# A change to a kernel

A Trainium2 kernel in raw Bass. Each change is traced through the code before it is run; then its result is given, and at the end why.

## The inputs

From the reference program:

~~~python
kernel_name = 'mk_metaformer_d2_conv_nhwc768_r2_d189d4'
~~~

The reference program's inputs, by name, type and shape:

~~~text
x: float32 [1, 32, 32, 384]
L0_conv_qkv_w: float32 [384, 1152]
L0_conv_qkv_b: float32 [1152]
L0_conv_proj_w: float32 [384, 384]
L0_conv_proj_b: float32 [384]
L0_conv_rel_pos_h: float32 [63, 32]
L0_conv_rel_pos_w: float32 [63, 32]
L0_ffn_Wr: float32 [384, 8]
L0_ffn_br: float32 [8]
L0_ffn_Wgu: float32 [8, 384, 768]
L0_ffn_bgu: float32 [8, 768]
L0_ffn_Wd: float32 [8, 384, 384]
L0_ffn_bd: float32 [8, 384]
L1_conv_w_qkv: float32 [640, 384]
L1_conv_w_out: float32 [384, 384]
L1_ffn_Wg_s: float32 [1, 384, 768]
L1_ffn_Wu_s: float32 [1, 384, 768]
L1_ffn_Wd_s: float32 [1, 768, 384]
L1_ffn_Wg_r: float32 [8, 384, 768]
L1_ffn_Wu_r: float32 [8, 384, 768]
L1_ffn_Wd_r: float32 [8, 768, 384]
L1_ffn_W_router: float32 [384, 8]
L1_ffn_expert_bias: float32 [8]
~~~

## The kernel

This version passes the check below. Parts that the changes do not touch are left out, as marked.

~~~python
from contextlib import ExitStack
import concourse.bass as bass
from concourse import mybir
F32 = mybir.dt.float32
F32R = mybir.dt.float32r
I32 = mybir.dt.int32
U32 = mybir.dt.uint32
ACT = mybir.ActivationFunctionType
ALU = mybir.AluOpType
AX = mybir.AxisListType
P = 128
GRID = 32
T = GRID * GRID
NT = T // P
C = 384
KC = C // P
D = 32
G = P // D
QK_SCALE = D ** -0.5
REL_SCALE = D ** 0.5
BANK = 512
HALF = T // BANK
WIN = 7
MASKED = -float(2 ** 100)
E = 8
TOP = 2
ALPHA, LIMIT = 1.702, 7.0
ROUTED_BLOCKS = (TOP * T + E * (P - 1)) // P
REL = 2 * GRID - 1
class Steps:
    def __init__(self, eng, sem):
        self.eng, self.sem, self.n, self.off = eng, sem, 0, None
    def value(self):
        return self.n if self.off is None else self.off + self.n
    def wait(self, ins):
        self.n += 1
        ins.then_inc(self.sem, 1)
        self.eng.wait_ge(self.sem, self.value())
    def enter(self, turn, per_turn):
        self.first, self.per = self.n, per_turn
        self.off = turn * per_turn
    def leave(self, turns):
        assert self.n - self.first == self.per
        self.off = None
        self.n = self.first + self.per * turns
class Moe:
    def __init__(self, layer, inner, slots):
        self.layer, self.I, self.slots = layer, inner, slots
        self.IC = inner // P
        self.blocks = ROUTED_BLOCKS
        self.blocks_before = layer * ROUTED_BLOCKS
def build(nc, x, qkv_w, qk_b, v_b, proj_w, proj_b, rel_both, Wr0, br0, Wgu0, bgu0, Wd0, bd0,
# ... lines 53 to 56 left out
    def sb(name, shape, dt=F32):
        size = 2 if dt == mybir.dt.bfloat16 else 4
        for n in shape[1:]:
            size *= n
        t = nc.alloc_sbuf_tensor_at(name, shape, dt, offset=base[0])
        base[0] += size + (-size) % 64
        top[0] = max(top[0], base[0])
        return t
    moes = [Moe(0, 384, 4), Moe(1, 768, 2)]
    with ctx:
        def sem(name):
            return ctx.enter_context(nc.semaphore(name))
        X = sb("X", [P, NT, C])
# ... lines 70 to 75 left out
        ident = sb("ident", [P, P])
        before = sb("before", [P, P])
# ... lines 78 to 119 left out
        V = sb("V", [P, NT, C])
# ... lines 121 to 126 left out
        STACK = 4 * G * T
        def at(name, shape, offset, dt=F32):
            size = 4
            for n in shape[1:]:
                size *= n
            assert arena + offset + size <= nc.sbuf_usable_end, (name, arena + offset + size, nc.sbuf_usable_end)
            return nc.alloc_sbuf_tensor_at(name, shape, dt, offset=arena + offset)
        Q_HI, Q_LO, RH_HI, RH_LO, RW_HI, RW_LO = range(6)
        parts0 = at("parts0", [P, KC, 6, T], 0, F32R)
        PARTS = 4 * KC * 6 * T
        QA = [[at("QA00", [P, G, T], PARTS, F32R), at("QA01", [P, G, T], 0, F32R)]]
        KS = [[at("KS00", [P, G, T], PARTS + STACK, F32R), at("KS01", [P, G, T], STACK, F32R)]]
        QB = [[at("QB00", [P, G, T], PARTS + 2 * STACK, F32R), at("QB01", [P, G, T], 2 * STACK, F32R)]]
# ... lines 140 to 180 left out
        base[0] = shared_base
        got = nc.alloc_sbuf_tensor_at("got", [P, 4, TOP, C], F32, offset=shared_base)
        xb = sb("xb", [P, 4, C])
        xbT = sb("xbT", [P, 2, KC, P])
        yb = sb("yb", [P, 2, C])
        assert base[0] <= arena, (base[0], arena)
        PS = ctx.enter_context(nc.psum_tensor("PS", [P, 8, BANK], F32))
        xs = nc.dram_tensor("block_rows_in", [ROUTED_BLOCKS * P, C], F32, kind="Internal").ap()
        ys = nc.dram_tensor("block_rows_out", [ROUTED_BLOCKS * P, C], F32, kind="Internal").ap()
        key_rows = [nc.dram_tensor(f"key_rows{n}", [2 * D, T], F32, kind="Internal").ap() for n in range(2)]
        zero_rows = nc.dram_tensor("zero_rows", [2 * D, T], F32, kind="Internal").ap()
        mask_rows = nc.dram_tensor("mask_rows", [2 * D, T], F32, kind="Internal").ap()
        part_rows = nc.dram_tensor("part_rows", [KC, 6, P, T], F32, kind="Internal").ap()
        k_rows = nc.dram_tensor("k_rows", [KC, 2, P, T], F32, kind="Internal").ap()
        x_in = [sem(f"x_in{n}") for n in range(4)]
        const_in = sem("const_in")
        ident_ready = sem("ident_ready")
# ... lines 198 to 210 left out
        pool_step = sem("pool_step")
        var_ready = sem("var_ready")
        std_ready = sem("std_ready")
        xn_ready = sem("xn_ready")
        xT_psum = sem("xT_psum")
# ... lines 216 to 235 left out
        added_dve = sem("added_dve")
        added_pool = sem("added_pool")
        sums_psum = sem("sums_psum")
        weighted_copied = sem("weighted_copied")
        sums_copied = sem("sums_copied")
        inverted = sem("inverted")
        normalised = sem("normalised")
        proj_psum = sem("proj_psum")
        proj_dve = sem("proj_dve")
        xs_zeroed = sem("xs_zeroed")
        zero_ready = sem("zero_ready")
        logits_psum = sem("logits_psum")
        logits_act = sem("logits_act")
        route_psum = sem("route_psum")
        gap_ready = sem("gap_ready")
        exp_gap = sem("exp_gap")
        picked_ready = sem("picked_ready")
        rank_psum = sem("rank_psum")
        rows_ready = sem("rows_ready")
        tables_ready = sem("tables_ready")
        scattered = sem("scattered")
        shared_in = sem("shared_in")
        xn_hi_ready = sem("xn_hi_ready")
        xn_lo_ready = sem("xn_lo_ready")
        gu_hi_ready = sem("gu_hi_ready")
        gu_lo_ready = sem("gu_lo_ready")
        shared_psum = sem("shared_psum")
        shared_silu = sem("shared_silu")
        shared_hid = sem("shared_hid")
        shared_y = sem("shared_y")
        shared_added = sem("shared_added")
        w_in = sem("w_in")
        xb_in = [sem(f"xb_in{n}") for n in range(4)]
        bT_psum = sem("bT_psum")
        bT_act = sem("bT_act")
        gu_psum = sem("gu_psum")
        gate_act = sem("gate_act")
        pre_dve = sem("pre_dve")
        hid_done = sem("hid_done")
        hT_psum = sem("hT_psum")
        hT_copied = sem("hT_copied")
        y_psum = sem("y_psum")
        y_dve = sem("y_dve")
        y_stored = [sem("y_stored0"), sem("y_stored1")]
        got_in = [sem(f"got_in{n}") for n in range(4)]
        added = sem("added")
        out_done = sem("out_done")
        block = ctx.enter_context(nc.Block())
        A_DMAS = [[17, 7, 6], [10, 9, 8]]
        B_DMAS = [[16, 4, 4], [5, 5, 4]]
        W_LOAD = [16 * 4, 16 * 3]
        W_BEFORE = [0, E * W_LOAD[0]]
        PARTS_STORED = KC - 1
        K_DMAS = 2 * G
        def placed(dmas, layer, c):
            return 16 * sum(dmas[la][ch] for la in range(2) for ch in range(KC)
                            if (la, ch) <= (layer, c) and ch % 2 == c % 2)
        JOBS = [2 * KC * HALF + 16, (KC + 1) * HALF]
        def jobs(layer):
            if layer == 0:
                first = [("q", c, half) for half in range(HALF) for c in range(KC)]
                rel = [("relh", n, 0) for n in range(8)] + [("relw", n, 0) for n in range(8)]
                k = [("k", c, half) for c in range(KC) for half in range(HALF)]
                every = first + k[:HALF] + rel + k[HALF:]
            else:
                every = [("k", 0, 0), ("q", 0, 0), ("q", 1, 0), ("q", 2, 0),
                         ("k", 0, 1), ("q", 0, 1), ("q", 1, 1), ("q", 2, 1)]
            assert len(every) == JOBS[layer]
            return every
        EARLY_JOBS = [KC, KC + 1]
        LATE_JOBS = JOBS[0] - 2 * HALF
        def job_bank(layer, n):
            if layer == 0 and n >= LATE_JOBS:
                return 6 + n % 2
            return (n + 6) % 8
        def job_number(layer, kind, a):
            last = max(n for n, j in enumerate(jobs(layer)) if j[0] == kind and j[1] <= a)
            return JOBS[0] * layer + last + 1
        def q_part(layer, c, lo):
            return parts0[:, c, Q_LO if lo else Q_HI] if layer == 0 else q_part1[:, c, 1 if lo else 0]
        def k_part(layer, c, lo):
            return k_part0[:, c % 2, 1 if lo else 0] if layer == 0 else k_part1[:, 1 if lo else 0]
        def units(layer):
            out = []
            for half in range(HALF):
                for kt in range(NT):
                    lo, hi = (0, NT - 1) if layer == 0 else (kt - 1, kt + 1)
                    lo, hi = max(lo, 4 * half), min(hi, 4 * half + 3)
                    if lo <= hi:
                        out.append((half, kt, (lo - 4 * half) * P, (hi + 1 - 4 * half) * P))
            return out
        def rel_views(kind, lo, a, bank):
            src = PS[:, bank, 0:4 * KC * GRID].rearrange("p (r c n) -> p c r n", r=4, c=KC)
            if kind == "relh":
                return parts0[:, :, RH_LO if lo else RH_HI, a * P:(a + 1) * P].rearrange("p c (r n) -> p c r n", r=4), src
            return parts0[:, :, RW_LO if lo else RW_HI, :].rearrange("p c (n r) -> p c r n", r=GRID)[:, :, 4 * a:4 * a + 4, :], src
        U = [len(units(0)), len(units(1))]
        PV_BEFORE = [0, KC * U[0]]
        TILES = G * NT // HALF
        BLOCKS = KC * HALF
        def pieces(hb):
            return TILES * HALF if 0 < hb < BLOCKS else TILES
        def max_before(hb):
            return sum(pieces(n) for n in range(hb))
        TAIL_CUTS = 4
        SUMS_AT = [2, 0]
        TILE_UNITS = [6, 3]
        ROWS_AT = [6, 3]
        def keys_of(layer, qt):
            return (0, T) if layer == 0 else (max(qt - 1, 0) * P, min(qt + 2, NT) * P)
        def pieces_at(hb, v):
            n, count = TILE_UNITS[hb // BLOCKS], pieces(hb)
            return range(count * v // n, count * (v + 1) // n) if v < n else range(0)
        def exp_tile(layer, c, u):
            n = (U[0] * c + u) % 3 if layer == 0 else u % 2
            return expS2[:, :, :] if n == 2 else expS[:, 2 * n:2 * n + 2, :]
        def norm_buffers(hb):
            return (sum_exp2, weighted_exp2) if hb < BLOCKS and hb % 2 else (sum_exp, weighted_exp)
        PER_HALF = U[0] // HALF
        def adds_of(hb):
            return PER_HALF - 1 if hb < BLOCKS - 1 else PER_HALF - 2
        def adds_through(hb, v):
            return sum(adds_of(n) for n in range(hb)) + min(max(v, 1), adds_of(hb))
        def dve_heads(hb):
            return 1 if hb < BLOCKS - 1 else 2
        def normalised_before(hb):
            return (BLOCKS - 1 + TAIL_CUTS) * (hb // BLOCKS) + hb % BLOCKS
        def tile_of(hb, j):
            return hb // HALF % KC, j // (NT // HALF), hb % HALF * (NT // HALF) + j % (NT // HALF)
        def piece_place(hb, i):
            if hb % BLOCKS == 0:
                return i, 0, T, 2 * (i % 3)
            if hb < BLOCKS:
                return i // HALF, i % HALF * BANK, (i % HALF + 1) * BANK, 4 + i % 2
            return i, 0, T, 4 + i % 2
        FIRST, TURNS = 2, (ROUTED_BLOCKS - 2 - 3) // 4
        LAST = FIRST + 4 * TURNS
        def all_blocks(eng, step):
            for b in range(FIRST):
                step(b, b % 4, 4)
            with eng.Fori(0, TURNS) as i:
                for n in range(4):
                    step(i * 4 + (FIRST + n), (FIRST + n) % 4, 4)
            for b in range(LAST, ROUTED_BLOCKS):
                step(b, b % 4, ROUTED_BLOCKS - 1 - b)
        def evacuated(eng, layer, n):
            eng.wait_ge(job_dve, JOBS[0] * layer + n + 1)
        def chunk_of(w, f):
            return w[:, :, :].rearrange("p k (u n) -> p k u n", u=2)[:, :, :, f * P:(f + 1) * P]
        def flat(bank, banks):
            return PS[:, bank:bank + banks, :].rearrange("p b n -> p (b n)")
        @block.sync
        def _(sp):
            x_view = x.rearrange("(t p) c -> p t c", p=P)
            for n in range(4):
                sp.dma_start(X[:, 2 * n:2 * n + 2, :], x_view[:, 2 * n:2 * n + 2, :]).then_inc(x_in[n], 16)
            wqkv_view = qkv_w.rearrange("(k p) n -> p k n", p=P)
            sp.dma_start(Wqkv[0][:, :, 0:C], wqkv_view[:, :, 0:C]).then_inc(wq_in[0], 16)
# ... lines 394 to 404 left out
            sp.dma_start(xs.rearrange("(b p) c -> p b c", p=P),
                         zero_src[:, :].rearrange("p (a c) -> p a c", a=1).broadcast_to([P, ROUTED_BLOCKS, C])).then_inc(xs_zeroed, 16)
            placing = {}
            def place(dst, src, done):
                sp.dma_start(dst.bitcast(F32), src).then_inc(done, 16)
                placing[done.name] = placing.get(done.name, 0) + 1
            def place_heads(dst, rows, c, kind, done):
                order = "(g p) t -> p g t" if kind == "qk" else "(p g) t -> p g t"
                place(dst, rows.rearrange(order, g=G), done)
            def place_direct(dst, src, kind, done):
                for g in range(G):
                    rows = src[D * g:D * g + D] if kind == "qk" else src[g:P:G]
                    place(dst[:, g, :], rows.bitcast(F32), done)
            def place_same(dst, rows, done):
                place(dst, rows.rearrange("p (a t) -> p a t", a=1).broadcast_to([rows.shape[0], G, T]), done)
            def check(done, dmas):
                assert placing.pop(done.name) == dmas, (done.name, dmas)
# ... lines 422 to 437 left out
            def store_parts(c):
                sp.dma_start(part_rows[c].rearrange("n p t -> p n t"), parts0[:, c].bitcast(F32)).then_inc(parts_stored, 16)
            def store_k(c):
                sp.dma_start(k_rows[c].rearrange("n p t -> p n t"), k_part0[:, c % 2].bitcast(F32)).then_inc(k_stored, 16)
            def routed(layer):
                m = moes[layer]
                def load(b, place):
                    sp.dma_start(xb[:, place, :], xs[bass.ds(b * P, P), :]).then_inc(xb_in[place], 16)
                def step(b, place, more):
                    if more >= 4:
                        sp.wait_ge(bT_psum, b + (m.blocks_before + 1))
                        load(b + 4, place)
                    sp.wait_ge(y_dve, b + (m.blocks_before + 1))
                    sp.dma_start(ys[bass.ds(b * P, P), :], yb[:, place % 2, :]).then_inc(y_stored[place % 2], 16)
                sp.wait_ge(scattered, 16 * TOP * NT * (layer + 1))
                for b in range(4):
                    load(b, b)
# ... lines 455 to 508 left out
            def stack_direct(c):
                s = c % 2
                for lo in (0, D * 3):
                    place_direct(QA[1][s][lo:lo + D], q_part(1, c, False), "qk", a_in[s])
                place_direct(QB[1][s][0:D], q_part(1, c, True), "qk", b_in[s])
# ... lines 514 to 534 left out
        def _(pool):
            st = Steps(pool, pool_step)
            st.wait(pool.memset(ident[:, :], 0.0))
            st.wait(pool.affine_select(out=ident[:, :], in_=ident[:, :], compare_op=ALU.not_equal, fill=1.0,
                                       base=0, pattern=[[-1, P]], channel_multiplier=1))
            pool.sem_inc(ident_ready, 1)
# ... lines 541 to 572 left out
            for lo, hi, start, slope in ((0, 3, 0, 0), (3, 28, 0, 1), (28, 32, 25, 0)):
                n = hi - lo
                for rows, by_row in ((slice(D, 2 * D), True), (slice(2 * D, 3 * D), False)):
# ... lines 576 to 579 left out
                    st.wait(pool.affine_select(out=view, in_=view, compare_op=ALU.is_ge, fill=MASKED,
                                               base=start + WIN - 1 - (GRID - 1), pattern=pat(slope),
                                               channel_multiplier=1))
            pool.sem_inc(pool_const, 1)
            for layer in range(2):
                if layer == 0:
# ... lines 586 to 593 left out
                if layer:
                    pool.wait_ge(job_dve, job_number(1, "k", 0))
                    for dst, src in ((KS[1][0][0:D], k_part(1, 0, False)), (KS[1][0][3 * D:P], k_part(1, 0, True))):
                        for g in range(G):
                            pool.dma_start(dst[:, g, :].bitcast(F32), src[D * g:D * g + D].bitcast(F32)).then_inc(k_in[1], 16)
# ... lines 599 to 618 left out
                def normalise(hb, cuts):
                    n = BANK // cuts
                    sums, weighted = norm_buffers(hb)
                    pool.wait_ge(weighted_copied, hb + 1)
                    for i in range(cuts):
                        pool.wait_ge(inverted, normalised_before(hb) + i + 1)
                        at_half = hb % HALF * BANK + i * n
                        pool.tensor_tensor(attT[:, hb // HALF % KC, at_half:at_half + n], weighted[:, i * n:(i + 1) * n],
                                           sums[:, i * n:(i + 1) * n], ALU.mult).then_inc(normalised, 1)
# ... lines 628 to 636 left out
                def load_weights(gate_up, down, dst_gu, dst_d, done):
                    for n, src in enumerate(gate_up):
                        width = 2 * m.I // len(gate_up)
                        pool.dma_start(dst_gu[:, :, n * width:(n + 1) * width],
                                       src.rearrange("(k p) n -> p k n", p=P)).then_inc(done, 16)
                    pool.dma_start(dst_d, down.rearrange("(k p) n -> p k n", p=P)).then_inc(done, 16)
                def expert(e, slot):
                    one = lambda w: w[bass.ds(e, 1)].rearrange("a k n -> (a k) n")
                    gate_up, down = ([Wg_r, Wu_r], Wd_r) if layer else ([Wgu0], Wd0)
                    load_weights([one(w) for w in gate_up], one(down), Wgu[layer][:, slot], Wd[layer][:, slot], w_in)
                    if layer == 0:
                        pool.dma_start(bgu[:, slot, :], bgu0[bass.ds(e, 1)].rearrange("a n -> (a n)").partition_broadcast(P)).then_inc(w_in, 16)
                        pool.dma_start(bd[:, slot, :], bd0[bass.ds(e, 1)].rearrange("a n -> (a n)").partition_broadcast(P)).then_inc(w_in, 16)
                if layer:
                    load_weights([Wg_s, Wu_s], Wd_s, shared_gu[:, :, :], shared_d[:, :, :], shared_in)
                early = 1 if layer else m.slots
                for q in range(early):
                    if q:
                        pool.wait_ge(w_in, W_BEFORE[layer] + q * W_LOAD[layer])
                    expert(q, q)
                if layer:
                    for f in range(m.IC):
                        pool.wait_ge(gu_hi_ready, f + 1)
                        pool.tensor_tensor(chunk_of(gu_lo, f), chunk_of(shared_gu, f), chunk_of(gu_hi, f).bitcast(F32),
                                           ALU.subtract).then_inc(gu_lo_ready, 1)
                pool.wait_ge(rows_ready, layer + 1)
                if layer == 0:
                    pool.wait_ge(xs_zeroed, 16)
                for k in range(TOP):
                    for t in range(NT):
                        pool.indirect_dma_start(
                            xs[:, :], bass.IndirectOffsetOnAxis(ap=row_i[:, k, t:t + 1], axis=0),
                            Xn[:, t, :], None).then_inc(scattered, 16)
                for q in range(early, m.slots):
                    pool.wait_ge(w_in, W_BEFORE[layer] + q * W_LOAD[layer])
                    pool.wait_ge(shared_psum, HALF * m.IC)
                    expert(q, q)
                pool.wait_ge(tables_ready, layer + 1)
                with pool.Fori(m.slots, E) as q:
                    done = pool.value_load(end_i[layer][0:1, bass.ds(q, 1)], min_val=1, max_val=m.blocks)
                    pool.wait_ge(w_in, (q * W_LOAD[layer] + W_BEFORE[layer]))
                    pool.wait_ge(y_dve, done + m.blocks_before)
                    expert(q, q % m.slots)
                for par in range(2):
                    pool.wait_ge(y_stored[par], 16 * (layer + 1) * ((m.blocks + 1 - par) // 2))
                for t in range(NT):
                    if t >= 4 or layer:
                        pool.wait_ge(added, NT * layer + max(t - 3, 0))
                    for k in range(TOP):
                        pool.indirect_dma_start(
                            got[:, t % 4, k, :], None, ys[:, :],
                            bass.IndirectOffsetOnAxis(ap=row_i[:, k, t:t + 1], axis=0)).then_inc(got_in[t % 4], 16)
        @block.scalar
        def _(act):
            def ln_and_transposes(n):
                def root(half):
                    act.wait_ge(var_ready, 2 * n + half + 1)
                    tiles = slice(NT // 2 * half, NT // 2 * (half + 1))
                    act.activation(std[:, tiles], var_eps[:, tiles], ACT.Sqrt).then_inc(std_ready, 1)
                def copy(half, kc):
                    act.wait_ge(xT_psum, 6 * n + 3 * half + kc + 1)
                    act.activation(XnT[:, kc, half * BANK:(half + 1) * BANK], PS[:, 3 * half + kc, :],
                                   ACT.Copy).then_inc(xT_act, 1)
# ... lines 700 to 707 left out
            for layer in range(2):
# ... lines 709 to 711 left out
                for n, (kind, a, b) in enumerate(jobs(layer)):
                    act.wait_ge(job_psum, JOBS[0] * layer + n + 1)
                    bank = job_bank(layer, n)
                    cols = slice(b * BANK, (b + 1) * BANK)
                    if kind == "q":
                        if layer == 0:
                            act.activation(q32[:, a, cols], PS[:, bank, :], ACT.Identity, bias=qk_bias[:, a:a + 1])
                            act.activation(q_part(0, a, False)[:, cols], PS[:, bank, :], ACT.Identity,
                                           bias=qk_bias[:, a:a + 1]).then_inc(hi_act, 1)
                        else:
                            act.activation(q_part(1, a, False)[:, cols], PS[:, bank, :], ACT.Copy).then_inc(hi_act, 1)
                        continue
                    if kind == "k":
                        if layer == 0:
                            if a == 2:
                                act.wait_ge(k_in[0], 16 * K_DMAS)
                            act.activation(k_part(0, a, False)[:, cols], PS[:, bank, :], ACT.Identity,
                                           bias=qk_bias[:, KC + a:KC + a + 1]).then_inc(hi_act, 1)
                        else:
                            act.activation(k_part(1, a, False)[:, cols], PS[:, bank, :], ACT.Copy).then_inc(hi_act, 1)
                        continue
                    dst, src = rel_views(kind, False, a, bank)
                    act.activation(dst, src, ACT.Copy).then_inc(hi_act, 1)
                base = PV_BEFORE[layer]
                def copy_rows(c, half, pair):
                    hb = BLOCKS * layer + HALF * c + half
                    if pair == 0:
                        act.wait_ge(nmax_psum, hb + 1)
                        act.wait_ge(b_in[c % 2], placed(B_DMAS, layer, c))
                    rows = 1 if layer == 0 else D
                    for g in (2 * pair, 2 * pair + 1):
                        last = act.activation(QB[layer][c % 2][D:D + rows, g, half * BANK:(half + 1) * BANK],
                                              PS[D * g:D * g + rows, 4, :], ACT.Copy)
                    last.then_inc(nmax_act, 1)
# ... lines 746 to 763 left out
                def buffers_free(hb):
                    kept = 2 if layer == 0 else 1
                    if hb >= kept:
                        act.wait_ge(normalised, normalised_before(hb - kept + 1))
                def copy_weighted(hb):
                    c, half = hb // HALF % KC, hb % HALF
                    act.wait_ge(pv_done, base + U[layer] * c + U[layer] // 2 * (half + 1))
                    buffers_free(hb)
                    act.activation(norm_buffers(hb)[1][:, :], PS[:, 6, :], ACT.Copy).then_inc(weighted_copied, 1)
                def copy_sums(hb):
                    act.wait_ge(sums_psum, hb + 1)
                    buffers_free(hb)
                    act.activation(norm_buffers(hb)[0][:, :], PS[:, 7, :], ACT.Copy).then_inc(sums_copied, 1)
# ... lines 777 to 799 left out
                def round_weights(chunks):
                    act.wait_ge(shared_in, 16 * 3)
                    for f in chunks:
                        act.activation(chunk_of(gu_hi, f), chunk_of(shared_gu, f), ACT.Copy).then_inc(gu_hi_ready, 1)
# ... lines 804 to 830 left out
                def copy_xT(b, par):
                    act.wait_ge(bT_psum, b + (o + 1))
                    if not (isinstance(b, int) and b < 2):
                        act.wait_ge(gu_psum, b + (o - 1))
                    act.activation(xbT[:, par].rearrange("p k n -> p (k n)"), PS[:, 6, 0:C], ACT.Copy).then_inc(bT_act, 1)
                def gate(b, par):
                    if layer:
                        act.wait_ge(gu_psum, b + (o + 1))
                    else:
                        act.wait_ge(pre_dve, b + 1)
                    if not (isinstance(b, int) and b < 2):
                        act.wait_ge(hid_done, b + (o - 1))
                    if layer:
                        act.activation(gated[layer][:, par, 0:m.I], flat(3 * par, 3)[:, 0:m.I], ACT.Silu).then_inc(gate_act, 1)
                    else:
                        act.activation(gated[layer][:, par, 0:m.I], pre[:, par, 0:m.I], ACT.Sigmoid, scale=ALPHA).then_inc(gate_act, 1)
                def copy_hT(b, par):
                    act.wait_ge(hT_psum, b + (o + 1))
                    if not (isinstance(b, int) and b < 2):
                        act.wait_ge(y_psum, b + (o - 1))
                    act.activation(hidT[layer][:, par, 0:3].rearrange("p k n -> p (k n)"),
                                   PS[:, 3 * par, 0:3 * P], ACT.Copy).then_inc(hT_copied, 1)
                def step(b, place, more):
                    par = place % 2
                    copy_hT(b, par)
                    if more >= 2:
                        copy_xT(b + 2, par)
                    if more >= 1:
                        gate(b + 1, 1 - par)
# ... lines 860 to 864 left out
        def _(dve):
            st = Steps(dve, dve_step)
            def normalise(n, half, eps):
                tiles = range(NT // 2 * half, NT // 2 * (half + 1))
                ts = slice(tiles[0], tiles[-1] + 1)
                for t in tiles:
                    last = dve.bn_aggr(mv[:, t, :], stats[:, t, :])
                st.wait(last)
                dve.tensor_scalar(var_eps[:, ts], mv[:, ts, 1], eps, None, ALU.add).then_inc(var_ready, 1)
                dve.wait_ge(std_ready, 2 * n + half + 1)
                st.wait(dve.reciprocal(rstd[:, ts], std[:, ts]))
                for t in tiles:
                    dve.tensor_scalar(Xn[:, t, :], X[:, t, :], mv[:, t, 0:1], rstd[:, t:t + 1],
                                      ALU.subtract, ALU.mult).then_inc(xn_ready, 1)
            def copy_transposes(n):
                for kc in (1, 2):
                    dve.wait_ge(xT_psum, 6 * n + 3 + kc + 1)
                    dve.tensor_copy(XnT[:, kc, BANK:2 * BANK], PS[:, 3 + kc, :]).then_inc(xT_dve, 1)
            def statistics(t, sem, count):
                dve.wait_ge(sem, count)
                last = dve.bn_stats(stats[:, t, :], X[:, t, :])
                if t % (NT // 2) == NT // 2 - 1:
                    st.wait(last)
            for layer in range(2):
# ... lines 889 to 911 left out
                def maxima(hb, some):
                    for i in some:
# ... lines 914 to 923 left out
                        dve.tensor_reduce(dst, src, axis=AX.XY if hb == 0 else AX.X,
                                          op=ALU.max, negate=True).then_inc(max_done, 1)
                def merge(hb):
                    c, half = hb // HALF % KC, hb % HALF
                    dst = nmax[:, c, :].rearrange("p (g h n) -> p g h n", g=G, h=HALF)[:, :, half, :]
                    dve.wait_ge(max_done, max_before(hb + 1))
                    dve.tensor_tensor(dst, nmax_part[:, 0], nmax_part[:, 1], ALU.min).then_inc(max_merged, 1)
                def reciprocals(hb, cuts):
                    dve.wait_ge(sums_copied, hb + 1)
                    n, sums = BANK // cuts, norm_buffers(hb)[0]
                    for i in range(cuts):
                        dve.reciprocal(sums[:, i * n:(i + 1) * n], sums[:, i * n:(i + 1) * n]).then_inc(inverted, 1)
# ... lines 936 to 1003 left out
                count = PS[:, 7, NT * E:2 * NT * E].rearrange("p (t e) -> p t e", e=E)
                st.wait(dve.tensor_copy(tile_cum[0][:, :, :], count))
                for r, shift in enumerate((1, 2, 4)):
                    src, dst = tile_cum[r], tile_cum[r + 1]
# ... lines 1008 to 1025 left out
                st.wait(dve.tensor_reduce(row_f[:, :, :], place_k[:, :, :, :], axis=AX.X, op=ALU.add))
                dve.tensor_copy(row_i[:, :, :], row_f[:, :, :]).then_inc(rows_ready, 1)
                nr = ROUTED_BLOCKS
                st.wait(dve.tensor_tensor(blk_ge[:, 0:nr], iota_blk[:, 0:nr].rearrange("p (b a) -> p b a", a=1).broadcast_to([P, nr, E]),
# ... lines 1030 to 1033 left out
                st.wait(dve.tensor_copy(ord_i[layer][:, 0:nr], ord_f[:, 0:nr]))
                dve.sem_inc(tables_ready, 1)
                o = m.blocks_before
                if layer:
# ... lines 1038 to 1042 left out
                def copy_hT(b, par):
                    dve.wait_ge(hT_psum, b + (o + 1))
                    if not (isinstance(b, int) and b < 2):
                        dve.wait_ge(y_psum, b + (o - 1))
                    dve.tensor_copy(hidT[layer][:, par, 3:6].rearrange("p k n -> p (k n)"),
                                    PS[:, 3 * par + 1, 0:3 * P]).then_inc(hT_copied, 1)
                def hidden(b, par):
                    I = m.I
# ... lines 1051 to 1071 left out
                def stored_before(b, par):
                    return b * 8 + (layer * 16 * ((m.blocks + 1 - par) // 2) - 8 * par)
                def copy_y(b, par):
                    if layer == 0:
                        q = dve.value_load(ord_i[layer][0:1, bass.ds(b, 1)], min_val=0, max_val=E - 1)
                    dve.wait_ge(y_psum, b + (o + 1))
                    if layer or not (isinstance(b, int) and b < 2):
                        dve.wait_ge(y_stored[par], stored_before(b, par))
                    if layer:
                        dve.tensor_copy(yb[:, par, :], PS[:, 7, 0:C]).then_inc(y_dve, 1)
                    else:
                        dve.tensor_tensor(yb[:, par, :], PS[:, 7, 0:C],
                                          bd[:, bass.ds(q % m.slots, 1), :].rearrange("p a n -> p (a n)"), ALU.add).then_inc(y_dve, 1)
                def step(b, place, more):
                    par = place % 2
                    if layer:
                        copy_hT(b, par)
                    if more >= 1:
                        hidden(b + 1, 1 - par)
                    copy_y(b, par)
# ... lines 1092 to 1099 left out
                if layer == 0:
                    st.leave(TURNS)
                for b in range(LAST, m.blocks):
                    step(b, b % 4, m.blocks - 1 - b)
                for t in range(NT):
                    if layer:
                        dve.wait_ge(shared_y, t + 1)
                        dve.tensor_tensor(X[:, t, :], X[:, t, :], PS[:, 3 + t % 3, 0:C], ALU.add).then_inc(shared_added, 1)
                        dve.wait_ge(shared_added, t + 1)
                    dve.wait_ge(got_in[t % 4], 64 * layer + 32 * (t // 4 + 1))
                    st.wait(dve.scalar_tensor_tensor(X[:, t, :], got[:, t % 4, 0, :], weight[:, 0, t:t + 1], X[:, t, :],
                                                     ALU.mult, ALU.add))
                    dve.scalar_tensor_tensor(X[:, t, :], got[:, t % 4, 1, :], weight[:, 1, t:t + 1], X[:, t, :],
                                             ALU.mult, ALU.add).then_inc(added, 1)
                    if layer == 0:
                        statistics(t, added, t + 1)
                        if t % (NT // 2) == NT // 2 - 1:
                            normalise(2, t // (NT // 2), 1e-6)
        @block.tensor
        def _(pe):
            pe.wait_ge(ident_ready, 1)
            def run_jobs(layer, first, end):
                pe.wait_ge(wq_in[layer], 16)
                for n, (kind, a, b) in list(enumerate(jobs(layer)))[first:end]:
                    bank = job_bank(layer, n)
                    if layer == 0 and n >= LATE_JOBS + 2:
                        evacuated(pe, layer, n - 2)
                    elif n >= 8:
                        evacuated(pe, layer, n - 8)
                    if kind in ("q", "k"):
                        if layer == 0 and kind == "k" and (a, b) == (0, 0):
                            pe.wait_ge(wk_in, 16)
                        col = (0 if kind == "q" else C) + a * P
                        for kc in range(KC):
                            last = pe.matmul(PS[:, bank, :], Wqkv[layer][:, kc, col:col + P], XnT[:, kc, b * BANK:(b + 1) * BANK],
                                             start=kc == 0, stop=kc == KC - 1)
                    else:
                        if a == 0 and kind == "relh":
                            evacuated(pe, layer, HALF * KC - 1)
                            pe.wait_ge(rel_ready, 1)
                        for r in range(4):
                            i = 4 * a + r
                            rhs = (q32[:, :, i * GRID:(i + 1) * GRID] if kind == "relh" else
                                   q32[:, :, :].rearrange("p c (h w) -> p c h w", w=GRID)[:, :, :, i])
                            table = rel_diff[:, i] if kind == "relh" else relw_bd[:, i:i + GRID, :]
                            last = pe.matmul(PS[:, bank, r * KC * GRID:(r + 1) * KC * GRID].rearrange("p (c n) -> p c n", c=KC),
                                             table.rearrange("p j g -> p (j g)"), rhs, start=r == 0, stop=r == 3, skip_group_check=True)
                    last.then_inc(job_psum, 1)
            def transposes(n):
                layer = n // 2
                for half in range(HALF):
                    if n % 2:
                        pe.wait_ge(proj_dve, NT * layer + 3 * (half + 1))
                    for kc in range(KC):
                        for t in range(4 * half, 4 * half + 4):
                            pe.wait_ge(xn_ready, NT * n + t + 1)
                            last = pe.transpose(PS[:, 3 * half + kc, (t % 4) * P:(t % 4 + 1) * P], Xn[:, t, kc * P:(kc + 1) * P], ident[:, :])
                        last.then_inc(xT_psum, 1)
                    pe.wait_ge(xT_act, 4 * n + 3 + half)
                    if half:
                        pe.wait_ge(xT_dve, 2 * (n + 1))
                    if n % 2:
                        pe.wait_ge(const_in, 16 * 4)
                        pe.wait_ge(proj_dve, NT * layer + 7 + half)
                        for kc in range(KC):
                            last = pe.matmul(PS[0:E, 6 + half, :], router_w[:, layer, kc, :], XnT[:, kc, half * BANK:(half + 1) * BANK],
                                             start=kc == 0, stop=kc == KC - 1)
                        last.then_inc(logits_psum, 1)
                    elif half == 0:
                        run_jobs(layer, 0, EARLY_JOBS[layer])
            for layer in range(2):
                transposes(2 * layer)
                run_jobs(layer, EARLY_JOBS[layer], JOBS[layer])
                v_col, v_width = (2 * C, C) if layer == 0 else (C + P, P)
                njobs = len(jobs(layer))
                for n in range(njobs - 8, njobs):
                    evacuated(pe, layer, n)
                def values(t):
                    if layer == 0 and t == 0:
                        pe.wait_ge(wv_in, 16)
                    if t >= 2:
                        pe.wait_ge(v_copied, NT * layer + t - 1)
                    for kc in range(KC):
                        last = pe.matmul(PS[:, 6 + t % 2, 0:v_width], XnT[:, kc, t * P:(t + 1) * P],
                                         Wqkv[layer][:, kc, v_col:v_col + v_width], start=kc == 0, stop=kc == KC - 1)
                    last.then_inc(v_psum, 1)
                def max_piece(hb, i):
                    j, k0, k1, bank = piece_place(hb, i)
                    c, g, qt = tile_of(hb, j)
                    number = max_before(hb) + i
                    lo, hi = keys_of(layer, qt)
                    lo, hi = max(lo, k0), min(hi, k1)
                    if hb % BLOCKS == 0:
# ... lines 1193 to 1198 left out
                    for k in range(lo, hi, BANK):
                        n = min(k + BANK, hi) - k
                        last = pe.matmul(PS[:, bank + (k - lo) // BANK, 0:n], QA[layer][c % 2][:, g, qt * P:(qt + 1) * P],
                                         KS[layer][c % 2][:, g, k:k + n], start=True, stop=True)
                    last.then_inc(max_psum, 1)
                def maxima_rows(hb):
                    if 0 < hb < BLOCKS:
                        pe.wait_ge(max_merged, hb)
                    else:
                        pe.wait_ge(max_done, max_before(hb + 1))
                    for n in range(NT // HALF):
                        for g in range(G):
                            c, column = hb // HALF % KC, NT * g + hb % HALF * (NT // HALF) + n
                            last = pe.matmul(PS[D * g:D * g + D, 4, n * P:(n + 1) * P],
                                             nmax[:, c, column:column + 1].broadcast_to([P, D]), ident[:, :],
                                             start=n == 0, stop=n == NT // HALF - 1, skip_group_check=True)
                    last.then_inc(nmax_psum, 1)
                def scores(c, u, pair):
# ... lines 1217 to 1222 left out
                    for j in range(2):
# ... lines 1224 to 1226 left out
                        pe.matmul(PS[:, 2 * pair + j, lo:hi], keys, QA[layer][c % 2][:, g, queries],
                                  start=True, stop=False)
                        last = pe.matmul(PS[:, 2 * pair + j, lo:hi], keys, QB[layer][c % 2][:, g, queries],
                                         start=False, stop=True)
                    last.then_inc(score_psum, 1)
                def probabilities(c, u, g):
                    half, kt, lo, hi = units(layer)[u]
                    return exp_tile(layer, c, u)[:, g // 2, (g % 2) * BANK + lo:(g % 2) * BANK + hi]
                def weighted(c, u):
                    half, kt, lo, hi = units(layer)[u]
                    first, last_one = u % (U[layer] // 2) == 0, (u + 1) % (U[layer] // 2) == 0
                    pe.wait_ge(exp_done, 2 * (PV_BEFORE[layer] + U[layer] * c + u + 1))
                    if first and (layer or c or half):
                        pe.wait_ge(weighted_copied, 2 * (KC * layer + c) + half)
                    for g in range(G):
                        vcol = P * c + D * g if layer == 0 else D * g
                        last = pe.matmul(PS[D * g:D * g + D, 6, lo:hi], V[:, kt, vcol:vcol + D], probabilities(c, u, g),
                                         start=first, stop=last_one, skip_group_check=True)
                    last.then_inc(pv_done, 1)
                def sums(c, u):
                    half, kt, lo, hi = units(layer)[u]
                    first, last_one = u % (U[layer] // 2) == 0, (u + 1) % (U[layer] // 2) == 0
                    if first:
                        pe.wait_ge(sums_copied, 2 * (KC * layer + c) + half)
                    for g in range(G):
                        last = pe.matmul(PS[D * g:D * g + D, 7, lo:hi], ones[:, 0:D], probabilities(c, u, g),
                                         start=first, stop=last_one, skip_group_check=True)
                    if last_one:
                        last.then_inc(sums_psum, 1)
                def totals(hb):
# ... lines 1257 to 1261 left out
                    for g in range(G):
                        last = pe.matmul(PS[D * g:D * g + D, 7, :], ones[:, 0:D], exp_acc[:, hb % 2, g, :],
                                         start=True, stop=not end, skip_group_check=True)
                    if end:
                        for g in range(G):
                            last = pe.matmul(PS[D * g:D * g + D, 7, :], ones[:, 0:D], probabilities(KC - 1, U[0] - 1, g),
                                             start=False, stop=True, skip_group_check=True)
                    last.then_inc(sums_psum, 1)
                pe.wait_ge(a_in[0], placed(A_DMAS, layer, 0))
# ... lines 1271 to 1312 left out
                    pe.wait_ge(normalised, (BLOCKS - 1 + TAIL_CUTS) * layer + (BLOCKS - 1 if t < NT // HALF else BLOCKS + t - NT // HALF))
                    if t == 0:
                        pe.wait_ge(wproj_in, 16 * (layer + 1))
                    for kc in range(KC):
                        last = pe.matmul(PS[:, t, 0:C], attT[:, kc, t * P:(t + 1) * P], Wproj[layer][:, kc, :],
                                         start=kc == 0, stop=kc == KC - 1)
                    last.then_inc(proj_psum, 1)
                m = moes[layer]
                transposes(2 * layer + 1)
                pe.wait_ge(logits_act, 2 * (layer + 1))
                for t in range(NT):
                    last = pe.transpose(PS[:, 6, t * E:(t + 1) * E], logits_t[0:E, t * P:(t + 1) * P], ident[0:E, 0:E])
                last.then_inc(route_psum, 1)
                def ranks():
                    pe.wait_ge(picked_ready, layer + 1)
                    pk = picked[:, :, :].rearrange("p t e -> p (t e)")
                    pe.matmul(PS[:, 7, 0:NT * E], before[:, :], pk, start=True, stop=True)
                    pe.matmul(PS[:, 7, NT * E:2 * NT * E], ones[:, :], pk, start=True, stop=True).then_inc(rank_psum, 1)
                o = m.blocks_before
                if layer == 0:
                    ranks()
                else:
                    for n in range(HALF * m.IC):
                        half, f = n // m.IC, n % m.IC
                        cols = slice(half * BANK, (half + 1) * BANK)
                        pe.wait_ge(xn_lo_ready, KC * (half + 1))
                        pe.wait_ge(gu_lo_ready, f + 1)
                        if n >= 3:
                            pe.wait_ge(shared_hid, n - 2)
                        for up in range(2):
                            hidden = slice(up * m.I + f * P, up * m.I + (f + 1) * P)
                            products = [(w[:, kc, hidden], rows[:, cols]) for kc in range(KC) for w, rows in
                                        ((gu_hi, xn_hi[:, kc]), (gu_hi, xn_lo[kc]), (gu_lo, xn_hi[:, kc]))]
                            for i, (w, rows) in enumerate(products):
                                last = pe.matmul(PS[:, 2 * (n % 3) + up, :], w, rows, start=i == 0, stop=i == len(products) - 1)
                        last.then_inc(shared_psum, 1)
                        if n == 1:
                            ranks()
                pe.wait_ge(tables_ready, layer + 1)
                def transpose_x(b, place):
                    before_layer = layer * ((m.blocks + 3 - place) // 4)
                    pe.wait_ge(xb_in[place], b * 4 + (16 + 16 * before_layer - 4 * place))
                    if not (isinstance(b, int) and b == 0):
                        pe.wait_ge(bT_act, b + o)
                    for kc in range(KC):
                        last = pe.transpose(PS[:, 6, kc * P:(kc + 1) * P], xb[:, place, kc * P:(kc + 1) * P], ident[:, :])
                    last.then_inc(bT_psum, 1)
                starts = list(range(0, 2 * m.I, BANK))
# ... lines 1361 to 1374 left out
                def transpose_h(b, par):
                    pe.wait_ge(hid_done, b + (o + 1))
                    for i in range(m.IC):
                        last = pe.transpose(PS[:, 3 * par + i // 3, (i % 3) * P:(i % 3 + 1) * P],
                                            hid[layer][:, par, i * P:(i + 1) * P], ident[:, :])
                    last.then_inc(hT_psum, 1)
                def down(b, par):
                    per = 2 if layer else 1
                    q = pe.value_load(ord_i[layer][0:1, bass.ds(b, 1)], min_val=0, max_val=E - 1)
                    pe.wait_ge(hT_copied, b * per + (per + layer * ROUTED_BLOCKS))
                    if not (isinstance(b, int) and b == 0):
                        pe.wait_ge(y_dve, b + o)
                    s = q % m.slots
                    for i in range(m.IC):
                        last = pe.matmul(PS[:, 7, 0:C], hidT[layer][:, par, i, :], Wd[layer][:, bass.ds(s, 1), i, :],
                                         start=i == 0, stop=i == m.IC - 1)
                    last.then_inc(y_psum, 1)
                def step(b, place, more):
                    par = place % 2
                    if more >= 1:
                        gate_up(b + 1, 1 - par, starts[:-1])
                    transpose_h(b, par)
                    if more >= 2:
                        transpose_x(b + 2, (place + 2) % 4)
                    if more >= 1:
                        gate_up(b + 1, 1 - par, starts[-1:])
                    down(b, par)
# ... lines 1402 to 1415 left out
_OUT = ((1, 32, 32, 384), "float32")
def kernel(**inputs):
# ... lines 1418 to 1437 left out
    args = {k: nc.dram_tensor(f"in_{k}", v.shape, mybir.dt.from_np(v.dtype), kind="ExternalInput").ap()
            for k, v in arrays.items()}
    out = nc.dram_tensor("out_0", (T, C), mybir.dt.from_np(np.dtype(_OUT[1])), kind="ExternalOutput").ap()
# ... lines 1441 to 1444 left out
~~~

## The check

Each version is built for the chip and then run in the instruction-level simulator with its race detector on. The run must end, and the outputs must be finite and agree with the reference within bounds. A version can fail by a data race, a semaphore race, a deadlock, NaN or inf, wrong values, a read of memory that it has not written, or a refusal by the build. The simulator fills memory that was never written with NaN and refuses most reads of bytes that still belong to an earlier tile. The race detector takes semaphore waits and drains, with what follows from them, as order. Queue order serves between TensorE's matmuls and transposes, except in the row-tile case below; on another engine it does not order a compute instruction's write after an earlier compute instruction's read, whatever the distance. It also counts as data races, when nothing orders them, two engines on one PSUM bank and 32-partition quadrant, reads included; two matmuls from different row tiles of one tiling mode into one bank and quadrant; and two Pool instructions in which different Q7 cores both read or both write the same 16 partitions, the cores being counted from each operand's start partition. A wait on an engine's compute instruction covers its earlier compute instructions. Most reads of SBUF or PSUM bytes last written under another tensor's name are refused, padding included.

## Change 1, to the kernel above

~~~diff
--- before.py
+++ after.py
@@ -1118,6 +1118,17 @@
         @block.tensor
         def _(pe):
             pe.wait_ge(ident_ready, 1)
+            def keep_busy(bank, count):
+                for n in range(count):
+                    pe.matmul(PS[:, bank, 0:P], ident[:, :], ident[:, :], start=True, stop=True)
+            keep_busy(7, 4)
+            for n in range(2):
+                pe.wait_ge(x_in[n], 16)
+                keep_busy(7, 2)
+            pe.wait_ge(var_ready, 1)
+            keep_busy(7, 1)
+            pe.wait_ge(std_ready, 1)
+            keep_busy(7, 1)
             def run_jobs(layer, first, end):
                 pe.wait_ge(wq_in[layer], 16)
                 for n, (kind, a, b) in list(enumerate(jobs(layer)))[first:end]:
@@ -1168,6 +1179,12 @@
                     elif half == 0:
                         run_jobs(layer, 0, EARLY_JOBS[layer])
             for layer in range(2):
+                if layer:
+                    pe.wait_ge(y_dve, ROUTED_BLOCKS)
+                    keep_busy(5, 8)
+                    for t in range(4):
+                        pe.wait_ge(got_in[t], 32)
+                        keep_busy(5, 6)
                 transposes(2 * layer)
                 run_jobs(layer, EARLY_JOBS[layer], JOBS[layer])
                 v_col, v_width = (2 * C, C) if layer == 0 else (C + P, P)
@@ -1331,6 +1348,12 @@
                 o = m.blocks_before
                 if layer == 0:
                     ranks()
+                    keep_busy(5, 8)
+                    pe.wait_ge(rows_ready, 1)
+                    keep_busy(5, 6)
+                    for n in range(NT):
+                        pe.wait_ge(scattered, 16 * TOP * (n + 1))
+                        keep_busy(5, 4)
                 else:
                     for n in range(HALF * m.IC):
                         half, f = n // m.IC, n % m.IC
~~~

### Trace

1. The diff, hunk by hunk.
 - Hunk 1 (top of the tensor block) defines `keep_busy(bank, count)`, which multiplies `ident` by `ident` into `PS[:, bank, 0:P]`. It runs 4+2+2+1+1 times on bank 7, between waits on `x_in[0]`, `x_in[1]`, `var_ready` and `std_ready`.
 - Hunk 2 (before `transposes(2)`, layer 1) waits for `y_dve` at `ROUTED_BLOCKS`, then writes bank 5, with waits on `got_in[0..3]` at 32.
 - Hunk 3 (after `ranks()`, layer 0) writes bank 5, waits for `rows_ready` at 1, then for `scattered` at 32, 64, ..., 256, with four matmuls after each wait.

2. Operands. `ident` is [P, P] F32, written by Pool and guarded by `pe.wait_ge(ident_ready, 1)`, which stands above the first `keep_busy`. Both operands are F32 in SBUF with K=M=N=128. The output is 128 fp32 columns, 512 bytes, inside one bank. `start=True, stop=True` makes each matmul a group of its own. Nothing reads the product. The operands are legal and the bytes are initialised.

3. Bank 7 at the start. Could another engine touch it? The first users are `transposes(0)` on banks 0 to 5, then job 0 on bank (0+6)%8=6 and job 1 on bank 7. Job 1 is a PE write with `start=kc == 0`. It overwrites, and it follows on the same TensorE queue, where matmuls complete in program order. ACT and DVE read bank 7 only after `job_psum`. That closes the bank.

4. The waits in hunk 1. Each `x_in[n]` gets exactly one DMA of 16, so a wait at 16 has a single source. `var_ready` at 1 comes from DVE `normalise(0, 0, ...)`, which needs statistics of tiles 0 to 3, that is `x_in[0]` and `x_in[1]`, and nothing from PE in the printed lines. `std_ready` at 1 comes from ACT `root(0)`, which waits only for `var_ready`. The call in `ln_and_transposes` is partly left out, but its copy waits for `xT_psum`, which needs `xn_ready`, which needs `std_ready` first. So root must already precede the copy. No cycle appears.

5. Hunk 2, `y_dve`. `ROUTED_BLOCKS` = (2048 + 8*127)//128 = 3064//128 = 23. DVE increments `y_dve` once per `copy_y`; layer 0 gives 23. The 23rd needs `y_psum` at 23, which PE's `down(22)` has issued before this point. The wait ends.

6. Hunk 2, bank 5. Does a reader remain? In layer 0 `transpose_h` uses bank 3*par + i//3 with IC=3, so banks 0 and 3. `gate_up` is left out, but its 768 columns need two banks per parity. Whatever reads them on DVE precedes the 23rd `y_dve`, and DVE's result needs ACT's `gate` through `gate_act`. Waiting for DVE's instruction covers its earlier ones. After that, the layer 0 tail on DVE reads `got`, `weight` and `X`, not PSUM. Next on PE is `transposes(2)`, which writes bank 5 at half 1, kc 2, behind in queue order. No bank conflict.

7. Hunk 2, `got_in`. Each `got_in[t]` receives two gathers, 32, for tile t, and two more for tile t+4. Can the wait at 32 be met by a mix? Pool issues tile 4 only after `pool.wait_ge(added, NT * layer + max(t - 3, 0))`, that is `added` >= 1. DVE's first `added` follows its own wait on `got_in[0]` at 32*(0//4+1) = 32. So 32 was reached by tile 0's two DMAs alone before any third was issued. The same holds for t=1, 2, 3 with `added` at 2, 3, 4. Thirty-two is the full count of everything in flight on that semaphore.

8. Hunk 3, bank 5. The last earlier users: projection tile 5, read by DVE and waited for with `pe.wait_ge(proj_dve, NT * layer + 7 + half)`, i.e. 8 at half 1; then the transpose of half 1, kc 2, copied by DVE and waited for with `pe.wait_ge(xT_dve, 2 * (n + 1))` = 4. Routing uses banks 6 and 7. The writes meet no printed reader. `rows_ready` at 1 hangs on `rank_psum`, which `ranks()` has attached to its own last matmul, so the wait ends.

9. Hunk 3, `scattered`. Question: which increments make it reach 32? The writer is Pool:
 `for k in range(TOP): for t in range(NT): pool.indirect_dma_start(xs[:, :], ..., Xn[:, t, :], None).then_inc(scattered, 16)`.
 That is 2*8 = 16 DMAs, issued one after another with no wait between them, all adding to one semaphore. Up to 256 increments are in flight together.
 - n=0: PE waits for 32. The intended source is DMA 0 and DMA 1 (k=0, t=0 and 1). But each DMA's 16 increments come one from each SDMA engine, and engines finish independently. Thirty-two can be 16+16 from the first two, or 14 from the first, 12 from the second and 6 from the third.
 - n=3: the wait for 128 can be met by any 128 of the 256.
 - n=7: the wait for 256 needs them all, and is unambiguous.
 The Trainium skill's DMA page states that two DMAs in flight sharing a semaphore let a later one's early completions fill the count, and asks for one semaphore per in-flight slot. Issue order on the Pool queue does not keep a later DMA's early increments from counting before an earlier DMA's last ones.

10. Does the passing code already take partial waits on `scattered`? Its only printed wait is `sp.wait_ge(scattered, 16 * TOP * NT * (layer + 1))`, 256 then 512, the full count each time. Several other streams that are waited for in parts are split: `x_in` by four, `xb_in` by four, `got_in` by four, `y_stored` by two. Within a layer, `w_in` on Pool is waited to its full issued count before each following `expert`. So the seven waits at 32 to 224 are a new kind here.

11. Does it matter that nothing is read after these waits? The matmuls behind them read only `ident` and write bank 5, so values stay right whichever increments arrive. The check, however, counts a wait that different increments can meet, whether or not data hangs on it. No line orders DMA 2 after PE's wait at 32, since Pool waits for nothing from PE inside the loop.

12. Deadlock through hunk 3. The full 256 needs Pool past `rows_ready` and `xs_zeroed` and past its early expert loads, which in the printed lines wait only for `w_in`. Lines 628 to 636 are left out, but any PE work they wait for would have to precede the routed blocks. Nothing printed makes a scatter wait for PE's block work, so the loop ends.

13. Weighing. Banks 7 and 5 are free at each new write, the operands are legal, and the other waits have single or complete sources. The values do not change. The one fault found is the partial waits on `scattered` with sixteen unordered DMAs on one semaphore; it is present whatever the schedule, since it concerns which increments may meet the wait. The remaining doubt is whether the detector treats DMAs of one Pool queue as completing in order; no stated rule supports that. The forecast is a semaphore race at the wait for 32.

Verdict before the run: it fails with a semaphore race (chance of passing: 23 in 100).

### Result

The version failed with a semaphore race.

~~~text
SemaphoreRace: PE (I-6151) waits for semaphore $168 scattered >= 32, which can be met by Pool (I-944) (incremented it to 16), Pool (I-947) (incremented it to 32) and also by Pool (I-986) (incremented it to 240), Pool (I-989) (incremented it to 256): on hardware the wait may pass after either.
~~~

## Trying a fix

Step 9 found this: PE's wait for `scattered` >= 32 counts Pool I-944 and I-947, yet I-986 and I-989 may meet it. The repair tried here is to pace PE by Pool's in-order issue and wait on `scattered` only for all 256, leaving other `scattered` waits intact.

~~~diff
--- before.py
+++ after.py
@@ -255,4 +255,5 @@
         tables_ready = sem("tables_ready")
         scattered = sem("scattered")
+        scatter_issued = sem("scatter_issued")
         shared_in = sem("shared_in")
         xn_hi_ready = sem("xn_hi_ready")
@@ -668,4 +669,6 @@
                             xs[:, :], bass.IndirectOffsetOnAxis(ap=row_i[:, k, t:t + 1], axis=0),
                             Xn[:, t, :], None).then_inc(scattered, 16)
+                        if layer == 0 and t % TOP == TOP - 1:
+                            pool.sem_inc(scatter_issued, 1)
                 for q in range(early, m.slots):
                     pool.wait_ge(w_in, W_BEFORE[layer] + q * W_LOAD[layer])
@@ -1353,5 +1356,7 @@
                     keep_busy(5, 6)
                     for n in range(NT):
-                        pe.wait_ge(scattered, 16 * TOP * (n + 1))
+                        pe.wait_ge(scatter_issued, n + 1)
+                        if n == NT - 1:
+                            pe.wait_ge(scattered, 16 * TOP * NT)
                         keep_busy(5, 4)
                 else:
~~~

Pool adds one to `scatter_issued` after every second scatter of layer 0, eight in all, and its increments follow queue order, so each PE wait has one source. The wait on `scattered` is for all 256, and layer 1's scatters follow those increments through SP's full wait and the stored blocks. The new risks are the detector's view of bare increments between DMAs, and a fault in the `got_in` or `y_dve` waits that the first message hid. Chance of passing: 84 in 100.

The patched version passed the check.

The run confirms that the partial waits on `scattered` were the fault; the patched version was not run on a chip. The patch cures it: each round takes one ordered `scatter_issued` increment, and the wait for 256, which the change already had, stays. What it gives up is pacing by landed data in the first seven rounds. A semaphore for each pair of scatters, in Pool's loop, would have kept that, with SP's wait changed to cover them all (not run).

## Why change 1 failed

On a semaphore that only DMAs increment, an increment that a wait does not count is safe only when it is ordered after that wait or after the increments that the wait counted; of the later scatters neither holds. The checker's message names two of those scatters, and by the Trainium skill's DMA page DMAs in flight on one semaphore can fill each other's count. Before the change the printed lines waited only for the full total, in `sp.wait_ge(scattered, 16 * TOP * NT * (layer + 1))`.

On a chip the early pass is real, but the matmuls behind it read `ident` and write bank 5, which nothing reads before it is overwritten, so the printed code shows no harm: only the checker objects (not run).

The trace in hindsight. The forecast was right. Steps 9 and 11 decided it and hold. One detail of step 3 is false: jobs 0 to 2 run between the two halves of `transposes(0)`, through `elif half == 0: run_jobs(layer, 0, EARLY_JOBS[layer])`, not after banks 0 to 5 are all written; its finding on bank 7 does not depend on that order. The result settles the doubt of step 13 for this wait: the detector does not take the increments of these scatters, DMAs of one Pool queue, as landing in order. Since the patched version passes with hunks 1 and 2 untouched, the check finds no fault in the writes to banks 5 and 7 or in the `got_in`, `y_dve` and `x_in` waits, as steps 3 to 8 argued. Steps 4, 6 and 12 leaned partly on left-out lines.

To carry over. When a change adds a wait below the full total on a semaphore that several DMAs increment, check that each increment the wait does not count is ordered after the wait or after the increments it counts, even if the wait only paces work.
